# A change to a kernel

A Trainium2 kernel in raw Bass. Each change is traced through the code before it is run; then its result is given, and at the end why.

## The inputs

From the reference program:

~~~python
kernel_name = 'mk_lm_tower_d1_tok_ids256_r4_63e016'
~~~

The reference program's inputs, by name, type and shape:

~~~text
x: int32 [8, 512]
L0_tok_E0: float32 [25000, 75]
L0_tok_E1: float32 [25000, 75]
L0_tok_W0: float32 [75, 64]
L0_tok_b0: float32 [64]
L0_tok_W1: float32 [75, 64]
L0_tok_b1: float32 [64]
L0_tok_Wa: float32 [64, 1]
L0_tok_ba: float32 [1]
L0_attn_Q: float32 [8, 32, 64]
L0_attn_K: float32 [8, 32, 64]
L0_attn_VO: float32 [8, 64, 64]
L0_ffn_W1: float32 [64, 256]
L0_ffn_b1: float32 [256]
L0_ffn_Wg: float32 [256, 8]
L0_ffn_bg: float32 [8]
L0_ffn_Wd: float32 [8, 256, 64]
L0_ffn_bd: float32 [8, 64]
~~~

## The kernel

This version passes the check below. Parts that the changes do not touch are left out, as marked.

~~~python
from contextlib import ExitStack
import numpy as np
import concourse.bass as bass
from concourse import mybir
FP32 = mybir.dt.float32
FP32R = mybir.dt.float32r
INT32 = mybir.dt.int32
ALU = mybir.AluOpType
ACT = mybir.ActivationFunctionType
AX = mybir.AxisListType
B, T, C = 8, 512, 64
EMB = 75
H, R = 8, 32
HID, NE = 256, 8
P = 128
J = T // P
HG = P // R
G = H // HG
M = HID // P
NT = H * J
PAIRS = H // 2
PT = 2 * J
GR = 2 * PAIRS
QUAD = NT // GR
LEAD = 4
S_BANKS, ST_BANKS, SH_BANKS = 3, 2, 2
WARM = 1
P_BUFS = 2 * QUAD
VOW = 2 * C + 2
EW = C + 1
EPS = 1e-5
EXP_LN = "natural_log_exp_and_others"
GELU = "gelu_and_others"
QO, KO, FO, DO, WCOLS = 0, 256, 512, 768, 960
FIRST, LAST = -19, GR * B + 15
FIRST_KEYS = (1, 2)
BEFORE = (
    ("x_t", -8), ("vo30", 9), ("vo31", 9), ("y1", 16), ("e0_t", -14), ("e1_t", -14), ("vo00", 3), ("vo01", 3),
    ("p0", -13), ("p1", -13), ("row1", 0), ("x2_t", 12), ("vo10", 5), ("vo11", 5), ("k1", -2), ("vo20", 7), ("vo21", 7))
BEHIND = (
    ("x_t", -8), ("row1", 0), ("row2", 2), ("q0", -8), ("k0", -8), ("y2", 17), ("y3", 18), ("p0", -13), ("p1", -13),
    ("row3", 4), ("row0", -2), ("q1", -4), ("hid0", 13), ("hid1", 13), ("gate", 14), ("y0", 15))
OTHERS = {
    "gather": -18, "logits": -12, "alpha": -11, "blend": -11, "moments0": -10, "power0": -10, "normal0": -9, "xa": -9,
    "moments1": 10, "power1": 10, "normal1": 11, "route": 15, "out": 20}
OTHERS.update({f"{name}{h}": h - 6 for name in ("stackq", "stackk") for h in range(H)})
OTHERS.update({f"{name}{p}": 2 * p + at for name, at in (("parts", -2), ("shift", -2), ("ctx", 2), ("acc", 3)) for p in range(PAIRS)})
OTHERS.update({f"mix{j}": 16 + j for j in range(J)})
OTHERS.update({"ev0": 15, "ev1": 16, "ev2": 17, "ev3": 18})
WHEN = {**dict(BEFORE + BEHIND), **OTHERS}
MOVED = {("k1", 0): -2, ("row1", 0): 1, ("parts1", 0): 1, ("shift1", 0): 1}
MOVED.update({(f"stackk{h}", 0): 2 - h for h in range(H)})
MOVED.update({(name, 1): 5 for name in ("p0", "p1")})
MOVED.update({(name, 1): 4 for name in ("logits",)})
MOVED.update({(name, 1): 3 for name in ("alpha", "blend")})
MOVED.update({(name, 1): 2 for name in ("e0_t", "e1_t")})
MOVED.update({(name, 1): 3 for name in ("moments0", "power0", "normal0", "xa")})
MOVED.update({(name, 1): 2 for name in ("x_t", "q0", "k0")})
MOVED.update({("y0", B - 2): 2, ("y1", B - 2): 2, ("y2", B - 2): 1})
MOVED.update({(f"ev{j}", B - 2): 4 - j for j in range(J)})
MOVED.update({(f"mix{j}", B - 2): 3 for j in range(J)})
MOVED.update({(name, B - 1): -1 for name in ("moments1", "power1", "normal1", "x2_t", "hid0", "hid1", "gate", "route")})
SPARE = {("y0", B - 2): 0, ("y1", B - 2): 1, ("y2", B - 2): 2, ("y3", B - 2): 3,
         ("y0", B - 1): 4, ("y1", B - 1): 0, ("y2", B - 1): 1, ("y3", B - 1): 2,
         ("q1", 0): 3, ("k1", 0): 4}
ON_POOL = {B - 2: (0, 1, 2), B - 1: ()}
ON_DVE = ((B - 2, 3), (B - 1, 0), (B - 1, 1), (B - 1, 2), (B - 1, 3))
BR = 32
TWICE = ("p0", "p1", "row1", "x_t")
EARLY = (("p0", 1), ("p1", 1), ("row1", 0)) + tuple(("x_t", b) for b in range(B) if b != 1)
def due(s, name):
    return [b for b in range(B) if GR * b + WHEN[name] + MOVED.get((name, b), 0) == s]
def due_in(s, name, table):
    return [b for b in due(s, name) if ((name, b) in EARLY) == (table is BEFORE) or name not in TWICE]
def claims(s, table):
    return [(name, b) for name, _ in table for b in due_in(s, name, table)]
SLOTS = {(-4, 0): 1, (-4, 1): 2, (-4, 2): 1, (-3, 0): 1, (-3, 1): 1, (-3, 2): 1, (-2, 0): 1, (-1, 0): 1}
SLOTS.update({(s, q): n for s in range(3) for q, n in enumerate((1, 2, 1, 1, 1))})
SLOTS.update({(s, q): 1 for s in range(3, GR * B) for q in range(4)})
FIRST_TILE = {}
for _slot in sorted(SLOTS):
    FIRST_TILE[_slot] = sum(SLOTS[x] for x in sorted(SLOTS) if x < _slot)
def tiles(s, q):
    first = FIRST_TILE.get((s, q), 0)
    return [divmod(k, NT) for k in range(first, first + SLOTS.get((s, q), 0)) if k < NT * B]
CLAIMS = [use for s in range(FIRST, LAST) for table in (BEFORE, BEHIND) for use in claims(s, table) if use not in SPARE]
PLACE = {use: n for n, use in enumerate(CLAIMS)}
LINKS = {"alpha": 3, "ln1": 4, "ln2": 4, "gate": 7}
def lm_tower(nc, tokens, emb, emb_WB, wa_row, ba_col, weights, vo, vo_last, fb1, Wg, bg_bd, WdT, out):
    ctx = ExitStack()
    with ctx:
        def sb(name, shape, dt=FP32):
            return ctx.enter_context(nc.sbuf_tensor(name, shape, dt))
        def pb(name):
            return ctx.enter_context(nc.psum_tensor(name, [P, 512], FP32))
        def sem(name):
            return ctx.enter_context(nc.semaphore(name))
# ... lines 98 to 123 left out
        lsum = sb("lsum", [P, J])
        h_all = sb("h_all", [P, B, J, C])
        stats = [sb(f"stats{n}", [P, J, 6]) for n in range(2)]
        mv = [sb(f"mv{n}", [P, J, 2]) for n in range(2)]
# ... lines 128 to 133 left out
        raw_q = [sb(f"raw_q{g}", [P, 2, T], FP32R) for g in range(G)]
        raw_k = [sb(f"raw_k{g}", [P, 2, T], FP32R) for g in range(G)]
        qst = [sb(f"qst{n}", [3 * R + 2, H, T], FP32R) for n in range(2)]
        kst = [sb(f"kst{n}", [3 * R + 2, H, T], FP32R) for n in range(2)]
        neg_max = sb("neg_max", [P, NT])
        shift_s = [sb(f"shift_s{n}", [P, 2, PT], FP32R) for n in range(2)]
        shift_t = [sb(f"shift_t{n}", [2 * PT, P], FP32R) for n in range(2)]
        prob = sb("prob", [P, P_BUFS, T])
        ctx_s = [sb(f"ctx_s{n}", [P, T]) for n in range(2)]
        rden = sb("rden", [P, 2 * PAIRS, 2, 2])
        z = [sb(f"z{n}", [P, J, 2, C]) for n in range(2)]
        zsum = sb("zsum", [P, J, C])
        h1 = [sb(f"h1{n}", [P, J, C]) for n in range(2)]
        hid = [sb(f"hid{n}", [P, M, T]) for n in range(2)]
        bias = sb("bias", [2 * BR, NE * C], FP32R)
        share = sb("share", [2 * BR, P], FP32R)
        gl = sb("gl", [P, J, NE])
        gmax = sb("gmax", [P, J])
        gd = sb("gd", [P, J, NE])
        ge = sb("ge", [P, J, NE])
        gsum = sb("gsum", [P, J])
        gp = sb("gp", [P, J])
        geq = sb("geq", [P, J, NE])
        gtop = sb("gtop", [P, J])
        coef = [sb(f"coef{n}", [P, J, NE]) for n in range(2)]
        yb = sb("yb", [P, J, NE, C])
        yc = sb("yc", [P, NE, C])
        yw = [sb(f"yw{n}", [P, NE, C]) for n in range(2)]
        ysum = sb("ysum", [P, J, C])
        res = [sb(f"res{n}", [P, J, C]) for n in range(2)]
        s_ps = [pb(f"s_ps{n}") for n in range(S_BANKS)]
        st_ps = [pb(f"st_ps{n}") for n in range(ST_BANKS)]
        ctx_ps = pb("ctx_ps")
        sh_ps = [pb(f"sh_ps{n}") for n in range(SH_BANKS)]
        def bank(name, b):
            if (name, b) in SPARE:
                return (s_ps + st_ps)[SPARE[name, b]]
            return sh_ps[PLACE[name, b] % SH_BANKS]
        emb_loaded, w_loaded, vo_loaded, late_loaded = sem("emb_loaded"), sem("w_loaded"), sem("vo_loaded"), sem("late_loaded")
# ... lines 173 to 192 left out
        rden_ready, zsum_ready, acc_done = sem("rden_ready"), sem("zsum_ready"), sem("acc_done")
        gate_in, gate_exp, coef_ready = sem("gate_in"), sem("gate_exp"), sem("coef_ready")
        res_ready, out_stored = sem("res_ready"), [sem(f"out_stored{n}") for n in range(2)]
        mix_step, tail_step, tail_mixed = sem("mix_step"), sem("tail_step"), sem("tail_mixed")
        bias_ready = sem("bias_ready")
        link_sem = {name: sem(f"link_{name}") for name in LINKS}
        STACK = 6 * 16
        block = ctx.enter_context(nc.Block())
        def at_least(eng, sema, value):
            if value > 0:
                eng.wait_ge(sema, value)
        def stack_rows(eng, b, h, dst, src, slot, part):
            r = (h % HG) * R
            eng.dma_start(dst[b % 2][slot * R:(slot + 1) * R, h, :].bitcast(FP32),
                          src[h // HG][r:r + R, part, :].bitcast(FP32)).then_inc(stacked[h], 16)
        def stacks(h, n):
            return STACK * (n if h > 0 else n - 1)
        def stack_free(eng, b, h):
            at_least(eng, st_done, NT * (b - 2) + PT * (h // 2 + 1))
            at_least(eng, s_done, NT * (b - 1) + J * (h + 1))
        def stack_queries(eng, b, h):
            stack_free(eng, b, h)
            eng.wait_ge(high_ready[f"q{h // HG}"], b + 1)
            stack_rows(eng, b, h, qst, raw_q, 0, 0)
            stack_rows(eng, b, h, qst, raw_q, 2, 0)
            eng.wait_ge(emptied[f"q{h // HG}"], b + 1)
            stack_rows(eng, b, h, qst, raw_q, 1, 1)
        def stack_keys(eng, b, h):
            stack_free(eng, b, h)
            eng.wait_ge(high_ready[f"k{h // HG}"], b + 1)
            stack_rows(eng, b, h, kst, raw_k, 0, 0)
            stack_rows(eng, b, h, kst, raw_k, 1, 0)
            eng.wait_ge(emptied[f"k{h // HG}"], b + 1)
            stack_rows(eng, b, h, kst, raw_k, 2, 1)
        def store_shift(sp, b, p):
            sp.wait_ge(emptied[f"row{p}"], b + 1)
            at_least(sp, st_done, NT * (b - 2) + PT * (p + 1))
            for part in range(2):
                sp.dma_start(qst[b % 2][3 * R + part:3 * R + part + 1, 2 * p:2 * p + 2, :].bitcast(FP32).rearrange("o h (c q) -> o (h c) q", q=P),
                             shift_t[p % 2][part * PT:(part + 1) * PT, :].bitcast(FP32)).then_inc(shift_stored[p], 16)
        def mixed_before(b, j):
            return sum(k in ON_POOL.get(r, range(J)) for r in range(b + 1) for k in range(J if r < b else j))
        def store_out(sp, b):
            if b in ON_POOL:
                sp.wait_ge(res_ready, mixed_before(b, J))
                sp.wait_ge(tail_mixed, sum(row <= b for row, _ in ON_DVE))
            else:
                sp.wait_ge(res_ready, J * (b + 1))
            sp.dma_start(out[b, :, :].rearrange("(p j) c -> p (j c)", j=J), res[b % 2][:, :, :].rearrange("p j c -> p (j c)")).then_inc(out_stored[b % 2], 16)
        @block.sync
        def _(sp):
            sp.dma_start(idx[:, 0, :], tokens[0, :].rearrange("(p j) -> p j", j=J)).then_inc(idx_loaded, 16)
            sp.dma_start(emb_w[:, :, 0:C], emb_WB).then_inc(emb_loaded, 16)
            sp.dma_start(wa[:, :], wa_row.to_broadcast([EMB + 1, C])).then_inc(emb_loaded, 16)
            sp.dma_start(ba[:, :], ba_col).then_inc(emb_loaded, 16)
            for half_ in range(2):
                sp.dma_start(w_raw[half_ * C:(half_ + 1) * C, :], weights).then_inc(w_loaded, 16)
            sp.dma_start(idx[:, 1:B, :], tokens[1:B, :].rearrange("b (p j) -> p b j", j=J)).then_inc(idx_rest, 16)
            sp.dma_start(vo_raw[:, :, :], vo).then_inc(vo_loaded, 16)
            for half_ in range(2):
                sp.dma_start(vo_base[half_ * C:(half_ + 1) * C, :, :].rearrange("d p c -> d (p c)"), vo_last[half_:half_ + 1, :].to_broadcast([C, PAIRS * C])).then_inc(vo_loaded, 16)
            sp.dma_start(fb1_s[:, :], fb1).then_inc(late_loaded, 16)
            sp.dma_start(wg[:, :, :], Wg.rearrange("(m p) e -> p m e", p=P)).then_inc(late_loaded, 16)
            sp.dma_start(bg_bd_s[:, :], bg_bd.to_broadcast([P, NE + NE * C])).then_inc(late_loaded, 16)
            sp.dma_start(wd[:, :, :], WdT.rearrange("(m p) f -> p m f", p=P)).then_inc(late_loaded, 16)
            for s in range(FIRST, LAST):
                if s == -8:
                    for h in range(1, 6):
                        stack_queries(sp, 0, h)
                        if h not in FIRST_KEYS:
                            stack_keys(sp, 0, h)
                for p in range(1, PAIRS - 1):
                    if 0 in due(s, f"shift{p}"):
                        store_shift(sp, 0, p)
                if s == 1:
                    for h in range(6, H):
                        stack_queries(sp, 0, h)
                        stack_keys(sp, 0, h)
                for h in range(H):
                    for b in due(s, f"stackq{h}"):
                        if b > 0:
                            stack_queries(sp, b, h)
                    for b in due(s, f"stackk{h}"):
                        if b > 0:
                            stack_keys(sp, b, h)
                for p in range(PAIRS):
                    for b in due(s, f"shift{p}"):
                        if b > 0 or p == PAIRS - 1:
                            store_shift(sp, b, p)
                for b in due(s, "out"):
                    store_out(sp, b)
            for n in range(2):
                sp.wait_ge(out_stored[n], 16 * (B // 2))
        EMB_ALL, W_ALL, VO_ALL, LATE_ALL = 16 * 3, 16 * 2, 16 * 3, 16 * 4
        GP = nc.gpsimd
        def gather(pool, b):
            pool.wait_ge(idx_loaded if b == 0 else idx_rest, 16)
            at_least(pool, filled["e1_t"], b)
            for j in range(J):
                GP.indirect_dma_start(out=rows[b % 2][:, j, :], out_offset=None, in_=emb,
                                      in_offset=bass.IndirectOffsetOnAxis(ap=idx[:, b, j:j + 1], axis=0)
                                      ).then_inc(rows_loaded[j], 16)
        def mix_embeddings(eng, b):
            eng.wait_ge(alpha_ready, b + 1)
            ops = GP if b > 0 else nc.vector
            aflat = alpha[:, :, :].rearrange("p j n -> p (j n)").unsqueeze(2).to_broadcast([P, 2 * J, C])
            ops.tensor_tensor(lw[:, :, :], proj_s[:, :, :, 0:C].rearrange("p j n c -> p (j n) c"), aflat, ALU.mult).then_inc(mixed, 1)
            eng.wait_ge(mixed, b + 1)
            w4 = lw[:, :, :].rearrange("p (j n) c -> p j n c", n=2)
            ops.tensor_tensor(h_all[:, b, :, :], w4[:, :, 0, :], w4[:, :, 1, :], ALU.add).then_inc(h_ready, 1)
        def inverse_std(pool, b, n):
            pool.wait_ge(var_ready[n], b + 1)
            GP.tensor_tensor(rstd[n][:, :], var[n][:, :], half[:, :], ALU.pow).then_inc(rstd_ready[n], 1)
        def copy_x(pool, b):
            pool.wait_ge(link_sem["ln1"], LINKS["ln1"] * b + 3)
            at_least(pool, pv_done, NT // 2 * (b - 1))
            GP.tensor_copy(xa[b % 2][:, :, 0:C - 1], sq[0][:, :, 0:C - 1]).then_inc(xa_ready, 1)
        def accumulate_heads(eng, b, p):
            eng.wait_ge(emptied[f"vo{p}0"], b + 1)
            eng.wait_ge(emptied[f"vo{p}1"], b + 1)
            ops = GP if b < B - 1 or p < PAIRS - 1 else nc.vector
            zp = z[p % 2]
            at_least(eng, acc_done, PAIRS * b + p)
            ops.tensor_tensor(zsum[:, :, :], zp[:, :, 0, :], zp[:, :, 1, :], ALU.add).then_inc(zsum_ready, 1)
            eng.wait_ge(zsum_ready, PAIRS * b + p + 1)
            if p == 0:
                at_least(eng, res_ready, J * (b - 1))
                before = h_all[:, b, :, :]
            else:
                before = h1[b % 2][:, :, :]
            ops.tensor_tensor(h1[b % 2][:, :, :], before, zsum[:, :, :], ALU.add).then_inc(acc_done, 1)
        def mix(pool, b, j):
            if j not in ON_POOL.get(b, range(J)):
                return
            if b == B - 2 and j == 0:
                pool.wait_ge(xs_ready[1], B)
            pool.wait_ge(emptied[f"y{j}"], b + 1)
            pool.wait_ge(coef_ready, b + 1)
            before = mixed_before(b, j)
            k = 4 * before
            if j == 0:
                at_least(pool, out_stored[b % 2], 16 * (b // 2))
            at_least(pool, res_ready, before)
            cb = coef[b % 2][:, j, :].unsqueeze(2).to_broadcast([P, NE, C])
            GP.tensor_tensor(yc[:, :, :], yb[:, j, :, :], cb, ALU.mult).then_inc(mix_step, 1)
            pool.wait_ge(mix_step, k + 1)
            GP.tensor_tensor(yc[:, 0:4, :], yc[:, 0:4, :], yc[:, 4:8, :], ALU.add).then_inc(mix_step, 1)
            pool.wait_ge(mix_step, k + 2)
            GP.tensor_tensor(yc[:, 0:2, :], yc[:, 0:2, :], yc[:, 2:4, :], ALU.add).then_inc(mix_step, 1)
            pool.wait_ge(mix_step, k + 3)
            GP.tensor_tensor(yc[:, 0, :], yc[:, 0, :], yc[:, 1, :], ALU.add).then_inc(mix_step, 1)
            pool.wait_ge(mix_step, k + 4)
            GP.tensor_tensor(res[b % 2][:, j, :], yc[:, 0, :], h1[b % 2][:, j, :], ALU.add).then_inc(res_ready, 1)
        @block.gpsimd
        def _(pool):
            GP.memset(ident[:, :], 0.0).then_inc(ident_ready, 1)
            pool.wait_ge(ident_ready, 1)
            GP.affine_select(out=ident[:, :], in_=ident[:, :], compare_op=ALU.not_equal, fill=1.0, base=0,
                             pattern=[[-1, P]], channel_multiplier=1).then_inc(ident_ready, 1)
            GP.iota(rank[:, :], pattern=[[-1, NE]], base=NE, channel_multiplier=0,
                    allow_small_or_imprecise_dtypes=True).then_inc(const_ready, 1)
            GP.memset(half[:, :], -0.5).then_inc(const_ready, 1)
            pool.wait_ge(const_ready, 2)
            GP.memset(rows_t[C:EMB + 1, :, :], 1.0).then_inc(const_ready, 1)
            for s in range(FIRST, LAST):
                for b in due(s, "power1"):
                    inverse_std(pool, b, 1)
                for j in range(J):
                    for b in due(s, f"mix{j}"):
                        mix(pool, b, j)
                for b in due(s, "power0"):
                    inverse_std(pool, b, 0)
                for b in due(s, "xa"):
                    copy_x(pool, b)
                    if b == 0:
                        pool.wait_ge(xa_ready, 1)
                        for n in range(2):
                            GP.memset(kst[n][3 * R:3 * R + 2, :, :].bitcast(FP32), -1.0).then_inc(minus_ready, 1)
                            pool.wait_ge(minus_ready, n + 1)
                for p in range(PAIRS):
                    for b in due(s, f"acc{p}"):
                        if b < B - 1 or p < PAIRS - 1:
                            accumulate_heads(pool, b, p)
                for b in due(s, "blend"):
                    if b > 0:
                        mix_embeddings(pool, b)
                for b in due(s, "gather"):
                    gather(pool, b)
        AC = nc.scalar
        def exp_probs(act, b, t):
            act.wait_ge(st_done, NT * b + t + 1)
            at_least(act, pv_done, NT // 2 * b + t // 2 - P_BUFS // 2 + 1)
            AC.activation(prob[:, t % P_BUFS, :], st_ps[t % ST_BANKS][:, :], ACT.Exp, scale=-1.0).then_inc(p_done, 1)
        def rows_out(act, b, n):
            act.wait_ge(filled[f"e{n}_t"], b + 1)
            at_least(act, filled[f"p{n}"], b)
            AC.activation(rows_t[0:EMB, n, :], bank(f"e{n}_t", b)[0:EMB, :], ACT.Copy).then_inc(emptied[f"e{n}_t"], 1)
        def proj_out(act, b, n):
            act.wait_ge(filled[f"p{n}"], b + 1)
            at_least(act, mixed, b)
            AC.activation(proj_s[:, :, n, :], bank(f"p{n}", b)[:, 0:J * EW].rearrange("p (j c) -> p j c", c=EW), ACT.Copy).then_inc(emptied[f"p{n}"], 1)
        def alpha_weights(act, b):
            act.wait_ge(alpha_in, b + 1)
            AC.activation(alpha[:, :, :], logit[:, :, :], ACT.Exp).then_inc(alpha_exp, 1)
# ... lines 397 to 411 left out
        def direct_high_part(act, which):
            dst, scale = (qst, -1.0 / C ** 0.5) if which == "q" else (kst, 1.0)
            n = "qk".index(which)
            act.wait_ge(direct_done, n + 1)
            AC.activation(dst[0][0:3 * R, 0, :], st_ps[n][0:3 * R, :], ACT.Copy, scale=scale).then_inc(direct_high, 1)
        def first_shift_out(act):
            for d in range(2):
                act.wait_ge(first_turned, d + 1)
                src = bank("row0", 0) if d == 0 else ctx_ps
                ins = AC.activation(qst[0][3 * R:3 * R + 2, d, :], src[0:2, :], ACT.Copy)
                ins.then_inc(first_moved if d else emptied["row0"], 1)
        def row_out(act, b, p):
            act.wait_ge(filled[f"row{p}"], b + 1 if p else b)
            if p >= 2:
                at_least(act, shift_stored[p - 2], 32 * (b + 1 if p > 2 else b))
# ... lines 427 to 436 left out
        def gelu(act, b, m):
            act.wait_ge(filled[f"hid{m}"], b + 1)
            at_least(act, filled["y3"], b - 1)
            AC.activation(hid[b % 2][:, m, :], bank(f"hid{m}", b)[:, :], ACT.Gelu, bias=fb1_s[:, m:m + 1]).then_inc(emptied[f"hid{m}"], 1)
        def copy_experts(act, b, j):
            act.wait_ge(filled[f"y{j}"], b + 1)
            act.wait_ge(res_ready, mixed_before(b - 1, j + 1))
            AC.activation(yb[:, j, :, :].rearrange("p e c -> p (e c)"), bank(f"y{j}", b)[:, :], ACT.Copy).then_inc(emptied[f"y{j}"], 1)
        def gate_weights(act, b):
            act.wait_ge(gate_in, b + 1)
            AC.activation(ge[:, :, :], gd[:, :, :], ACT.Exp).then_inc(gate_exp, 1)
        @block.scalar
        def _(act):
            act.preload_act_table_set(EXP_LN)
            act.wait_ge(const_ready, 3)
            for s in range(FIRST, LAST):
# ... lines 453 to 500 left out
                        split_high(act, b, 0, which)
                        if b == 0 and which == "k":
                            for h in FIRST_KEYS:
                                stack_keys(act, b, h)
                for b in due(s, "q1"):
                    split_high(act, b, 1, "q")
                for n in range(2):
                    for b in due(s, f"p{n}"):
                        if b != 1:
                            proj_out(act, b, n)
                for b in due(s, "hid0"):
                    if b == 0:
                        act.wait_ge(late_loaded, LATE_ALL)
                    for m in range(M):
                        gelu(act, b, m)
                    act.preload_act_table_set(EXP_LN)
                for b in due(s, "gate"):
                    gate_weights(act, b)
        def links(dve, name, b, before=0):
            count = [before]
            def link(ins):
                count[0] += 1
                ins.then_inc(link_sem[name], 1)
                assert count[0] <= LINKS[name]
            def after():
                dve.wait_ge(link_sem[name], LINKS[name] * b + count[0])
            return link, after
        V = nc.vector
        def wide(small, n):
            return small.unsqueeze(2).to_broadcast([P, J, n])
        def row_max(dve, b, n):
            dve.wait_ge(s_done, NT * b + n + 1)
            V.tensor_reduce(neg_max[:, n:n + 1], s_ps[(NT * b + n) % S_BANKS][:, :], AX.X, ALU.min).then_inc(max_done, 1)
        def maxima(dve, s, q):
            for b, n in tiles(s, q):
                row_max(dve, b, n)
                if n % PT == PT - 1:
                    shift_parts(dve, b, n // PT)
        def logit_offsets(dve, b):
            link, after = links(dve, "alpha", b)
            dve.wait_ge(emptied["p0"], b + 1)
            dve.wait_ge(emptied["p1"], b + 1)
            logits = proj_s[:, :, :, C]
            link(V.tensor_reduce(lmax[:, :], logits, AX.X, ALU.max))
            after()
            at_least(dve, alpha_exp, b)
            V.tensor_tensor(logit[:, :, :], logits, wide(lmax[:, :], 2), ALU.subtract).then_inc(alpha_in, 1)
        def alpha_norm(dve, b):
            link, after = links(dve, "alpha", b, 1)
            dve.wait_ge(alpha_exp, b + 1)
            link(V.tensor_reduce(lsum[:, :], alpha[:, :, :], AX.X, ALU.add))
            after()
            link(V.reciprocal(lsum[:, :], lsum[:, :]))
            after()
            V.tensor_tensor(alpha[:, :, :], alpha[:, :, :], wide(lsum[:, :], 2), ALU.mult).then_inc(alpha_ready, 1)
        def source(b, n):
            return h_all[:, b, :, :] if n == 0 else h1[b % 2][:, :, :]
        def moments(dve, b, n):
            link, after = links(dve, f"ln{n + 1}", b)
            if n == 0:
                dve.wait_ge(h_ready, b + 1)
            else:
                dve.wait_ge(acc_done, PAIRS * (b + 1))
            for j in range(J):
                last = V.bn_stats(stats[n][:, j, :], source(b, n)[:, j, :])
            link(last)
            after()
            for j in range(J):
                last = V.bn_aggr(mv[n][:, j, :], stats[n][:, j, :])
            link(last)
            after()
            V.tensor_scalar(var[n][:, :], mv[n][:, :, 1], EPS, None, ALU.add).then_inc(var_ready[n], 1)
        def normalise(dve, b, n):
            link, after = links(dve, f"ln{n + 1}", b, 2)
            dve.wait_ge(rstd_ready[n], b + 1)
            if n == 0:
                at_least(dve, xa_ready, b)
            for j in range(J):
                last = V.tensor_scalar(sq[n][:, j, :], source(b, n)[:, j, :], mv[n][:, j, 0:1], rstd[n][:, j:j + 1], ALU.subtract, ALU.mult)
            link(last)
            after()
            at_least(dve, filled[("x_t", "x2_t")[n]], b)
            link(V.tensor_copy(xs[n][:, :, 0:C], sq[n][:, :, :]))
        def low_part(dve, b, n):
            links(dve, f"ln{n + 1}", b, 4)[1]()
            V.tensor_tensor(xs[n][:, :, C:2 * C], sq[n][:, :, :], xs[n][:, :, 0:C].bitcast(FP32), ALU.subtract).then_inc(xs_ready[n], 1)
        def split_low(dve, b, g, which):
            name = f"{which}{g}"
            raw, scale = (raw_q, -1.0 / C ** 0.5) if which == "q" else (raw_k, 1.0)
            dve.wait_ge(high_ready[name], b + 1)
            V.scalar_tensor_tensor(raw[g][:, 1, :], bank(name, b)[:, :], scale, raw[g][:, 0, :].bitcast(FP32), ALU.mult, ALU.subtract).then_inc(emptied[name], 1)
        def direct_low_part(dve, which):
            dst, slot, scale = (qst, 1, -1.0 / C ** 0.5) if which == "q" else (kst, 2, 1.0)
            n = "qk".index(which)
            low = dst[0][slot * R:(slot + 1) * R, 0, :]
            dve.wait_ge(direct_high, n + 1)
            V.scalar_tensor_tensor(low, st_ps[n][slot * R:(slot + 1) * R, :], scale, low.bitcast(FP32), ALU.mult, ALU.subtract).then_inc(direct_low, 1)
        def shift_parts(dve, b, p):
# ... lines 599 to 601 left out
            elif p >= 2:
                dve.wait_ge(filled[f"row{p - 2}"], b + 1 if p > 2 else b)
            else:
                at_least(dve, filled[f"row{p + 2}"], b)
# ... lines 606 to 609 left out
        def normalise_heads(dve, b, p, u):
            name = f"vo{p}{u}"
            dve.wait_ge(filled[name], b + 1)
            ps = bank(name, b)[:, 0:2 * VOW].rearrange("p (c w) -> p c w", w=VOW)
            own = rden[:, 2 * p + u, :, :]
            V.reciprocal(own, ps[:, :, 2 * C:2 * C + 2]).then_inc(rden_ready, 1)
            dve.wait_ge(rden_ready, 2 * (PAIRS * b + p) + u + 1)
            at_least(dve, acc_done, PAIRS * b + p - 1)
            V.tensor_tensor(z[p % 2][:, 2 * u:2 * u + 2, :, :], ps[:, :, 0:2 * C].rearrange("p c (h e) -> p c h e", e=C),
                            own.unsqueeze(3).to_broadcast([P, 2, 2, C]), ALU.mult).then_inc(emptied[name], 1)
        def gate_logits(dve, b):
            link, after = links(dve, "gate", b)
            dve.wait_ge(filled["gate"], b + 1)
            ps = bank("gate", b)[:, 0:J * NE].rearrange("p (j e) -> p j e", e=NE)
            V.tensor_tensor(gl[:, :, :], ps, bg_bd_s[:, 0:NE].unsqueeze(1).to_broadcast([P, J, NE]), ALU.add).then_inc(emptied["gate"], 1)
            dve.wait_ge(emptied["gate"], b + 1)
            link(V.tensor_reduce(gmax[:, :], gl[:, :, :], AX.X, ALU.max))
            after()
            V.tensor_tensor(gd[:, :, :], gl[:, :, :], wide(gmax[:, :], NE), ALU.subtract).then_inc(gate_in, 1)
        def rank_tops(dve, b):
            link, after = links(dve, "gate", b, 1)
            dve.wait_ge(gate_in, b + 1)
            link(V.tensor_scalar(geq[:, :, :], gd[:, :, :], 0.0, None, ALU.is_ge))
            after()
            link(V.tensor_tensor(geq[:, :, :], geq[:, :, :], rank[:, :].unsqueeze(1).to_broadcast([P, J, NE]), ALU.mult))
            after()
            link(V.tensor_reduce(gtop[:, :], geq[:, :, :], AX.X, ALU.max))
            after()
            link(V.tensor_tensor(geq[:, :, :], geq[:, :, :], wide(gtop[:, :], NE), ALU.is_equal))
        def route(dve, b):
            link, after = links(dve, "gate", b, 5)
            dve.wait_ge(gate_exp, b + 1)
            link(V.tensor_reduce(gsum[:, :], ge[:, :, :], AX.X, ALU.add))
            after()
            link(V.reciprocal(gp[:, :], gsum[:, :]))
            after()
            at_least(dve, res_ready, J * (b - 1))
            V.tensor_tensor(coef[b % 2][:, :, :], geq[:, :, :], wide(gp[:, :], NE), ALU.mult).then_inc(coef_ready, 1)
        def y_out(dve, b, j):
            dve.wait_ge(filled[f"y{j}"], b + 1)
            at_least(dve, res_ready, J * (b - 1) + j + 1)
            V.tensor_tensor(yb[:, j, :, :].rearrange("p e c -> p (e c)"), bank(f"y{j}", b)[:, :], bg_bd_s[:, NE:], ALU.add).then_inc(emptied[f"y{j}"], 1)
        def bias_rows(dve):
            V.memset(share[:, :].bitcast(FP32), 1.0 / BR).then_inc(bias_ready, 1)
            V.tensor_copy(bias[:, :], bg_bd_s[0:2 * BR, NE:]).then_inc(bias_ready, 1)
            dve.wait_ge(bias_ready, 2)
            low = bias[BR:2 * BR, :]
            V.tensor_tensor(low, bg_bd_s[BR:2 * BR, NE:], low.bitcast(FP32), ALU.subtract).then_inc(bias_ready, 1)
        def scale_experts(dve, b, j):
            k = ON_DVE.index((b, j))
            dve.wait_ge(filled[f"y{j}"], b + 1)
            dve.wait_ge(coef_ready, b + 1)
            dve.wait_ge(out_stored[b % 2], 16 * (b // 2))
            yk = yw[k % 2]
            V.tensor_tensor(yk[:, :, :], bank(f"y{j}", b)[:, :].rearrange("p (e c) -> p e c", c=C),
                            coef[b % 2][:, j, :].unsqueeze(2).to_broadcast([P, NE, C]), ALU.mult).then_inc(tail_step, 1)
            dve.wait_ge(tail_step, 2 * k + 1)
            V.tensor_reduce(ysum[:, k % J, :], yk[:, :, :].rearrange("p e c -> p c e"), AX.X, ALU.add).then_inc(tail_step, 1)
            dve.wait_ge(tail_step, 2 * k + 2)
            V.tensor_tensor(res[b % 2][:, j, :], ysum[:, k % J, :], h1[b % 2][:, j, :], ALU.add).then_inc(tail_mixed, 1)
        def head_values(dve):
            dve.wait_ge(vox_ready, 1)
            dve.wait_ge(vo_loaded, VO_ALL)
            dve.wait_ge(ident_ready, 2)
            for d in range(2):
                rows_ = slice(d * C, (d + 1) * C)
                V.tensor_tensor(vox[rows_, :, d * C:(d + 1) * C], vo_raw[rows_, :, :], vo_base[rows_, :, :], ALU.subtract).then_inc(vox_ready, 1)
                V.tensor_copy(vox[:, :, 2 * C + d:2 * C + d + 1], ident[:, (d + 1) * C - 1:(d + 1) * C].unsqueeze(1).to_broadcast([P, PAIRS, 1])).then_inc(vox_ready, 1)
        @block.vector
        def _(dve):
            for n in range(2):
                V.memset(xa[n][:, :, C - 1:C], 1.0).then_inc(ones_ready, 1)
# ... lines 682 to 684 left out
            dve.wait_ge(wa_ready, 1)
            V.tensor_reduce(wa_sum[:, :], wa_prod[:, :, :], AX.X, ALU.add).then_inc(wa_ready, 1)
            dve.wait_ge(wa_ready, 2)
            V.tensor_scalar(emb_w[:, :, C], wa_sum[:, :], ba[:, 0:1], None, ALU.add).then_inc(wa_ready, 1)
            dve.wait_ge(w_loaded, W_ALL)
            V.tensor_copy(w_hi[:, :], w_raw[:, :]).then_inc(w_split, 1)
            dve.wait_ge(w_split, 1)
            V.tensor_tensor(w_lo[:, :], w_raw[:, :], w_hi[:, :].bitcast(FP32), ALU.subtract).then_inc(w_split, 1)
            for s in range(FIRST, LAST):
                if 1 in due(s, "normal0"):
                    normalise(dve, 1, 0)
                    low_part(dve, 1, 0)
                for q in range(2):
                    maxima(dve, s, q)
                for b in due(s, "ev1"):
                    if b < B - 2:
                        y_out(dve, b, 1)
                for p in range(PAIRS):
                    for u in range(2):
                        for b in due(s, f"vo{p}{u}"):
                            normalise_heads(dve, b, p, u)
                for b in due(s, "k1"):
                    if b > 0:
                        split_low(dve, b, 1, "k")
                for q in range(2, QUAD):
                    maxima(dve, s, q)
                if 1 in due(s, "logits"):
                    logit_offsets(dve, 1)
                if 1 in due(s, "moments0"):
                    moments(dve, 1, 0)
                if s == -2:
                    for which in "qk":
                        split_low(dve, 0, 1, which)
                for b in due(s, "acc3"):
                    if b == B - 1:
                        accumulate_heads(dve, b, PAIRS - 1)
                for b in due(s, "e1_t"):
                    if b == 0:
                        dve.wait_ge(const_ready, 3)
                        dve.wait_ge(filled["e1_t"], 1)
                        V.tensor_copy(rows_t[0:EMB, 1, :], bank("e1_t", 0)[0:EMB, :]).then_inc(emptied["e1_t"], 1)
                        head_values(dve)
                for b in due(s, "route"):
                    rank_tops(dve, b)
                    route(dve, b)
                    if b == B - 2:
                        bias_rows(dve)
                    if b == B - 1:
                        for j in range(J):
                            scale_experts(dve, b, j)
                maxima(dve, s, QUAD)
                for b in due(s, "logits"):
                    if b != 1:
                        logit_offsets(dve, b)
                for b in due(s, "normal0"):
                    if b != 1:
                        normalise(dve, b, 0)
                        low_part(dve, b, 0)
                for b in due(s, "normal1"):
                    normalise(dve, b, 1)
                    low_part(dve, b, 1)
                for b in due(s, "moments1"):
                    moments(dve, b, 1)
                for b in due(s, "alpha"):
                    alpha_norm(dve, b)
                    if b < 1:
                        mix_embeddings(dve, b)
                for b in due(s, "moments0"):
                    if b != 1:
                        moments(dve, b, 0)
# ... lines 755 to 758 left out
                    for b in due(s, f"{which}0"):
                        split_low(dve, b, 0, which)
                for b in due(s, "q1"):
                    if b > 0:
                        split_low(dve, b, 1, "q")
                for b in due(s, "gate"):
                    if b == 0:
                        dve.wait_ge(late_loaded, LATE_ALL)
                        dve.wait_ge(const_ready, 2)
                    if b == B - 1:
                        scale_experts(dve, B - 2, J - 1)
                    gate_logits(dve, b)
                for j in (0, 2, 3):
                    for b in due(s, f"ev{j}"):
                        if b < B - 2:
                            y_out(dve, b, j)
        PE = nc.tensor
        claimed = []
        def claim(pe, name, b):
            if (name, b) in SPARE and b == 0:
                pe.wait_ge(direct_low, "qk".index(name[0]) + 1)
                return
            if (name, b) in SPARE:
                pe.wait_ge(max_done, NT * B)
                pe.wait_ge(p_done, NT * B)
                if b == B - 1 and name != "y0":
                    pe.wait_ge(emptied[f"y{int(name[1]) - 1}"], b)
                return
            n = PLACE[name, b]
            assert len(claimed) == n
# ... lines 789 to 802 left out
        def scores_t(pe, b, t):
            p, c, d = t // PT, (t % PT) // 2, t % 2
            h = 2 * p + d
            if b == 0 and t < 2:
                pe.wait_ge(first_moved if t else emptied["row0"], 1)
                pe.wait_ge(emptied["k1" if t else "q1"], 1)
            elif t % PT == 0:
                pe.wait_ge(shift_stored[p], 32 * (b + 1 if p else b))
            at_least(pe, p_done, NT * b + t - ST_BANKS + 1)
            PE.matmul(st_ps[t % ST_BANKS][:, :], kst[b % 2][:, h, c * P:(c + 1) * P], qst[b % 2][:, h, :],
# ... lines 813 to 824 left out
        def transposes(pe, name, b, pieces, rows_):
            claim(pe, name, b)
            for j, piece in enumerate(pieces):
                last = PE.transpose(bank(name, b)[0:rows_, j * P:(j + 1) * P], piece, ident[:, :])
            last.then_inc(filled[name], 1)
        def keep_warm(times):
            for _ in range(times):
                PE.matmul(ctx_ps[:, 0:P], ident[:, :], ident[:, :], start=True, stop=True)
# ... lines 833 to 849 left out
        def two_pass(out_ap, o, moving):
            PE.matmul(out_ap, w_hi[:, o:o + P], moving, start=True, stop=False)
            return PE.matmul(out_ap, w_lo[:, o:o + P], moving, start=False, stop=True)
        def project_qk(pe, b, g, which):
            name = f"{which}{g}"
            claim(pe, name, b)
            pe.wait_ge(emptied["x_t"], b + 1)
            two_pass(bank(name, b)[:, :], (QO if which == "q" else KO) + g * P, xt[0][:, :]).then_inc(filled[name], 1)
        def shift_row(pe, b, p):
            pe.wait_ge(shift_ready, PAIRS * b + p + 1)
            transposes(pe, f"row{p}", b, [shift_s[p % 2][:, :, :].bitcast(FP32).rearrange("p a t -> p (a t)")], 2 * PT)
        def direct_projection(pe, which):
            n = "qk".index(which)
            for part, (w, last) in enumerate(((w_hi, False), (w_lo, True))):
                o = DO + n * 3 * R
                ins = PE.matmul(st_ps[n][0:3 * R, :], w[:, o:o + 3 * R], xt[0][:, :], start=(part == 0), stop=last)
            ins.then_inc(direct_done, 1)
# ... lines 867 to 874 left out
        def score_slot(pe, s, q):
            for b, n in tiles(s, q):
                scores(pe, b, n)
        def project_out(pe, b, p, u):
            name = f"vo{p}{u}"
            claim(pe, name, b)
            pe.wait_ge(ctx_read, PAIRS * b + p + 1)
            for c in range(2):
                q = (2 * u + c) * P
                last = PE.matmul(bank(name, b)[:, c * VOW:(c + 1) * VOW], ctx_s[p % 2][:, q:q + P], vox[:, p, :], start=True, stop=True)
            last.then_inc(filled[name], 1)
        def hidden(pe, b, m):
            name = f"hid{m}"
            claim(pe, name, b)
            pe.wait_ge(emptied["x2_t"], b + 1)
            two_pass(bank(name, b)[:, :], FO + m * P, xt[1][:, :]).then_inc(filled[name], 1)
        def gate(pe, b):
# ... lines 892 to 899 left out
        def expert_bias(pe, b, j):
            name = f"y{j}"
            claim(pe, name, b)
            pe.wait_ge(bias_ready, 3)
            PE.matmul(bank(name, b)[:, :], share[:, :], bias[:, :], start=True, stop=False)
        def expert_part(pe, b, j, m):
# ... lines 906 to 909 left out
            if m == M - 1:
                last.then_inc(filled[name], 1)
        def experts(pe, b, j):
            for m in range(M):
                expert_part(pe, b, j, m)
        def next_layer_in(pe, b, n):
            pe.wait_ge(xs_ready[n], b + 1)
            transposes(pe, ("x_t", "x2_t")[n], b, [xs[n][:, j, :].bitcast(FP32) for j in range(J)], P)
        @block.tensor
        def _(pe):
            pe.wait_ge(ident_ready, 2)
            keep_warm(12)
            for s in range(FIRST, LAST):
# ... lines 923 to 945 left out
                for n in range(2):
                    if 1 in due(s, f"p{n}"):
                        embed_proj(pe, 1, n)
                if 0 in due(s, "row1"):
                    shift_row(pe, 0, 1)
                for u in range(2):
                    for b in due(s, f"vo0{u}"):
                        if b == 0 and u == 0:
                            pe.wait_ge(vox_ready, 5)
                        project_out(pe, b, 0, u)
                for b in due(s, "x2_t"):
                    next_layer_in(pe, b, 1)
                    if b == B - 1:
                        expert_bias(pe, B - 1, 3)
                        expert_part(pe, B - 2, 3, 0)
                for u in range(2):
                    for b in due(s, f"vo1{u}"):
                        project_out(pe, b, 1, u)
                for b in due(s, "k1"):
                    project_qk(pe, b, 1, "k")
                for u in range(2):
                    for b in due(s, f"vo2{u}"):
                        project_out(pe, b, 2, u)
                for q in range(2, QUAD):
                    score_slot(pe, s, q)
                    if -4 <= s < -1 and q == 2:
                        keep_warm(WARM)
                if 0 <= s < GR * B:
                    for t in range(2, QUAD):
                        scores_t(pe, s // GR, s % GR * QUAD + t)
                if 1 <= s <= GR * B:
                    for m in range(2):
                        context(pe, (s - 1) // GR, (s - 1) % GR * 2 + m)
                score_slot(pe, s, QUAD)
                for b in due_in(s, "x_t", BEHIND):
                    next_layer_in(pe, b, 0)
                for b in due(s, "row1"):
                    if b > 0:
                        shift_row(pe, b, 1)
                for b in due(s, "row2"):
                    shift_row(pe, b, 2)
                for which in "qk":
                    for b in due(s, f"{which}0"):
                        if b == 0 and which == "q":
                            pe.wait_ge(w_split, 2)
                            pe.wait_ge(emptied["x_t"], 1)
                            direct_projection(pe, "q")
                            direct_projection(pe, "k")
                        project_qk(pe, b, 0, which)
                        if b == 0 and which == "k":
                            keep_warm(3)
                for b in due(s, "y2"):
                    if b == B - 2:
                        expert_bias(pe, b, 2)
                    experts(pe, b, 2)
                    if b == B - 2:
                        expert_bias(pe, b, 3)
                        for j in range(3):
                            expert_bias(pe, B - 1, j)
                for b in due(s, "y3"):
                    if b != B - 2:
                        experts(pe, b, 3)
                for n in range(2):
                    for b in due_in(s, f"p{n}", BEHIND):
                        if b == 0 and n == 0:
                            pe.wait_ge(const_ready, 3)
                            pe.wait_ge(wa_ready, 3)
                        embed_proj(pe, b, n)
                        if b == 0 and n == 1:
                            keep_warm(28)
                for p in (3, 0):
                    for b in due(s, f"row{p}"):
                        if b == 0 and p == 0:
                            first_shift(pe)
                        else:
                            shift_row(pe, b, p)
                for b in due(s, "q1"):
# ... lines 1023 to 1034 left out
def kernel(x, L0_tok_E0, L0_tok_E1, L0_tok_W0, L0_tok_b0, L0_tok_W1, L0_tok_b1, L0_tok_Wa, L0_tok_ba,
# ... lines 1036 to 1041 left out
    VO = np.asarray(L0_attn_VO).reshape(PAIRS, 2, C, C)
# ... lines 1043 to 1057 left out
    aps = {n: nc.dram_tensor(n, v.shape, mybir.dt.from_np(v.dtype), kind="ExternalInput").ap() for n, v in arrays.items()}
    out = nc.dram_tensor("out", (B, T, C), FP32, kind="ExternalOutput").ap()
# ... lines 1060 to 1063 left out
~~~

## The check

Each version is built for the chip and then run in the instruction-level simulator with its race detector on. The run must end, and the outputs must be finite and agree with the reference within bounds. A version can fail by a data race, a semaphore race, a deadlock, NaN or inf, wrong values, a read of memory that it has not written, or a refusal by the build. The simulator fills memory that was never written with NaN and refuses most reads of bytes that still belong to an earlier tile.

## Change 1, to the kernel above

~~~diff
--- before.py
+++ after.py
@@ -26,6 +26,7 @@
 S_BANKS, ST_BANKS, SH_BANKS = 3, 2, 2
 WARM = 1
 P_BUFS = 2 * QUAD
+H1_BUFS = 3
 VOW = 2 * C + 2
 EW = C + 1
 EPS = 1e-5
@@ -36,17 +37,17 @@
 FIRST_KEYS = (1, 2)
 BEFORE = (
     ("x_t", -8), ("vo30", 9), ("vo31", 9), ("y1", 16), ("e0_t", -14), ("e1_t", -14), ("vo00", 3), ("vo01", 3),
-    ("p0", -13), ("p1", -13), ("row1", 0), ("x2_t", 12), ("vo10", 5), ("vo11", 5), ("k1", -2), ("vo20", 7), ("vo21", 7))
+    ("p0", -13), ("p1", -13), ("row1", 0), ("x2_t", 12), ("vo10", 5), ("vo11", 5), ("k1", -2), ("y3", 22), ("vo20", 7), ("vo21", 7))
 BEHIND = (
-    ("x_t", -8), ("row1", 0), ("row2", 2), ("q0", -8), ("k0", -8), ("y2", 17), ("y3", 18), ("p0", -13), ("p1", -13),
+    ("x_t", -8), ("row1", 0), ("row2", 2), ("q0", -8), ("k0", -8), ("y2", 17), ("p0", -13), ("p1", -13),
     ("row3", 4), ("row0", -2), ("q1", -4), ("hid0", 13), ("hid1", 13), ("gate", 14), ("y0", 15))
 OTHERS = {
     "gather": -18, "logits": -12, "alpha": -11, "blend": -11, "moments0": -10, "power0": -10, "normal0": -9, "xa": -9,
-    "moments1": 10, "power1": 10, "normal1": 11, "route": 15, "out": 20}
+    "moments1": 10, "power1": 10, "normal1": 11, "route": 15, "out": 24}
 OTHERS.update({f"{name}{h}": h - 6 for name in ("stackq", "stackk") for h in range(H)})
 OTHERS.update({f"{name}{p}": 2 * p + at for name, at in (("parts", -2), ("shift", -2), ("ctx", 2), ("acc", 3)) for p in range(PAIRS)})
-OTHERS.update({f"mix{j}": 16 + j for j in range(J)})
-OTHERS.update({"ev0": 15, "ev1": 16, "ev2": 17, "ev3": 18})
+OTHERS.update({"mix0": 16, "mix1": 17, "mix2": 18, "mix3": 24})
+OTHERS.update({"ev0": 15, "ev1": 16, "ev2": 17, "ev3": 22})
 WHEN = {**dict(BEFORE + BEHIND), **OTHERS}
 MOVED = {("k1", 0): -2, ("row1", 0): 1, ("parts1", 0): 1, ("shift1", 0): 1}
 MOVED.update({(f"stackk{h}", 0): 2 - h for h in range(H)})
@@ -56,9 +57,10 @@
 MOVED.update({(name, 1): 2 for name in ("e0_t", "e1_t")})
 MOVED.update({(name, 1): 3 for name in ("moments0", "power0", "normal0", "xa")})
 MOVED.update({(name, 1): 2 for name in ("x_t", "q0", "k0")})
+MOVED.update({(name, b): -4 for name in ("y3", "ev3", "out") for b in (B - 2, B - 1)})
 MOVED.update({("y0", B - 2): 2, ("y1", B - 2): 2, ("y2", B - 2): 1})
-MOVED.update({(f"ev{j}", B - 2): 4 - j for j in range(J)})
-MOVED.update({(f"mix{j}", B - 2): 3 for j in range(J)})
+MOVED.update({(f"ev{j}", B - 2): 19 - WHEN[f"ev{j}"] for j in range(J)})
+MOVED.update({(f"mix{j}", B - 2): 19 + j - WHEN[f"mix{j}"] for j in range(J)})
 MOVED.update({(name, B - 1): -1 for name in ("moments1", "power1", "normal1", "x2_t", "hid0", "hid1", "gate", "route")})
 SPARE = {("y0", B - 2): 0, ("y1", B - 2): 1, ("y2", B - 2): 2, ("y3", B - 2): 3,
          ("y0", B - 1): 4, ("y1", B - 1): 0, ("y2", B - 1): 1, ("y3", B - 1): 2,
@@ -143,7 +145,7 @@
         rden = sb("rden", [P, 2 * PAIRS, 2, 2])
         z = [sb(f"z{n}", [P, J, 2, C]) for n in range(2)]
         zsum = sb("zsum", [P, J, C])
-        h1 = [sb(f"h1{n}", [P, J, C]) for n in range(2)]
+        h1 = [sb(f"h1{n}", [P, J, C]) for n in range(H1_BUFS)]
         hid = [sb(f"hid{n}", [P, M, T]) for n in range(2)]
         bias = sb("bias", [2 * BR, NE * C], FP32R)
         share = sb("share", [2 * BR, P], FP32R)
@@ -316,18 +318,18 @@
             ops.tensor_tensor(zsum[:, :, :], zp[:, :, 0, :], zp[:, :, 1, :], ALU.add).then_inc(zsum_ready, 1)
             eng.wait_ge(zsum_ready, PAIRS * b + p + 1)
             if p == 0:
-                at_least(eng, res_ready, J * (b - 1))
+                at_least(eng, res_ready, J * (b - H1_BUFS + 1))
                 before = h_all[:, b, :, :]
             else:
-                before = h1[b % 2][:, :, :]
-            ops.tensor_tensor(h1[b % 2][:, :, :], before, zsum[:, :, :], ALU.add).then_inc(acc_done, 1)
+                before = h1[b % H1_BUFS][:, :, :]
+            ops.tensor_tensor(h1[b % H1_BUFS][:, :, :], before, zsum[:, :, :], ALU.add).then_inc(acc_done, 1)
         def mix(pool, b, j):
             if j not in ON_POOL.get(b, range(J)):
                 return
             if b == B - 2 and j == 0:
                 pool.wait_ge(xs_ready[1], B)
             pool.wait_ge(emptied[f"y{j}"], b + 1)
-            pool.wait_ge(coef_ready, b + 1)
+            pool.wait_ge(coef_ready, b + 1 if j < 3 else b + 2)
             before = mixed_before(b, j)
             k = 4 * before
             if j == 0:
@@ -342,7 +344,7 @@
             pool.wait_ge(mix_step, k + 3)
             GP.tensor_tensor(yc[:, 0, :], yc[:, 0, :], yc[:, 1, :], ALU.add).then_inc(mix_step, 1)
             pool.wait_ge(mix_step, k + 4)
-            GP.tensor_tensor(res[b % 2][:, j, :], yc[:, 0, :], h1[b % 2][:, j, :], ALU.add).then_inc(res_ready, 1)
+            GP.tensor_tensor(res[b % 2][:, j, :], yc[:, 0, :], h1[b % H1_BUFS][:, j, :], ALU.add).then_inc(res_ready, 1)
         @block.gpsimd
         def _(pool):
             GP.memset(ident[:, :], 0.0).then_inc(ident_ready, 1)
@@ -357,7 +359,7 @@
             for s in range(FIRST, LAST):
                 for b in due(s, "power1"):
                     inverse_std(pool, b, 1)
-                for j in range(J):
+                for j in (3, 0, 1, 2):
                     for b in due(s, f"mix{j}"):
                         mix(pool, b, j)
                 for b in due(s, "power0"):
@@ -510,6 +512,7 @@
                             proj_out(act, b, n)
                 for b in due(s, "hid0"):
                     if b == 0:
+                        act.preload_act_table_set(GELU)
                         act.wait_ge(late_loaded, LATE_ALL)
                     for m in range(M):
                         gelu(act, b, m)
@@ -554,7 +557,7 @@
             after()
             V.tensor_tensor(alpha[:, :, :], alpha[:, :, :], wide(lsum[:, :], 2), ALU.mult).then_inc(alpha_ready, 1)
         def source(b, n):
-            return h_all[:, b, :, :] if n == 0 else h1[b % 2][:, :, :]
+            return h_all[:, b, :, :] if n == 0 else h1[b % H1_BUFS][:, :, :]
         def moments(dve, b, n):
             link, after = links(dve, f"ln{n + 1}", b)
             if n == 0:
@@ -666,7 +669,7 @@
             dve.wait_ge(tail_step, 2 * k + 1)
             V.tensor_reduce(ysum[:, k % J, :], yk[:, :, :].rearrange("p e c -> p c e"), AX.X, ALU.add).then_inc(tail_step, 1)
             dve.wait_ge(tail_step, 2 * k + 2)
-            V.tensor_tensor(res[b % 2][:, j, :], ysum[:, k % J, :], h1[b % 2][:, j, :], ALU.add).then_inc(tail_mixed, 1)
+            V.tensor_tensor(res[b % 2][:, j, :], ysum[:, k % J, :], h1[b % H1_BUFS][:, j, :], ALU.add).then_inc(tail_mixed, 1)
         def head_values(dve):
             dve.wait_ge(vox_ready, 1)
             dve.wait_ge(vo_loaded, VO_ALL)
@@ -703,6 +706,9 @@
                     for u in range(2):
                         for b in due(s, f"vo{p}{u}"):
                             normalise_heads(dve, b, p, u)
+                for b in due(s, "ev3"):
+                    if b < B - 2:
+                        y_out(dve, b, 3)
                 for b in due(s, "k1"):
                     if b > 0:
                         split_low(dve, b, 1, "k")
@@ -724,6 +730,10 @@
                         dve.wait_ge(filled["e1_t"], 1)
                         V.tensor_copy(rows_t[0:EMB, 1, :], bank("e1_t", 0)[0:EMB, :]).then_inc(emptied["e1_t"], 1)
                         head_values(dve)
+                for b in due(s, "normal0"):
+                    if b != 1:
+                        normalise(dve, b, 0)
+                        low_part(dve, b, 0)
                 for b in due(s, "route"):
                     rank_tops(dve, b)
                     route(dve, b)
@@ -736,10 +746,6 @@
                 for b in due(s, "logits"):
                     if b != 1:
                         logit_offsets(dve, b)
-                for b in due(s, "normal0"):
-                    if b != 1:
-                        normalise(dve, b, 0)
-                        low_part(dve, b, 0)
                 for b in due(s, "normal1"):
                     normalise(dve, b, 1)
                     low_part(dve, b, 1)
@@ -768,7 +774,7 @@
                     if b == B - 1:
                         scale_experts(dve, B - 2, J - 1)
                     gate_logits(dve, b)
-                for j in (0, 2, 3):
+                for j in (0, 2):
                     for b in due(s, f"ev{j}"):
                         if b < B - 2:
                             y_out(dve, b, j)
@@ -963,6 +969,9 @@
                         project_out(pe, b, 1, u)
                 for b in due(s, "k1"):
                     project_qk(pe, b, 1, "k")
+                for b in due(s, "y3"):
+                    if b < B - 2:
+                        experts(pe, b, 3)
                 for u in range(2):
                     for b in due(s, f"vo2{u}"):
                         project_out(pe, b, 2, u)
@@ -1003,7 +1012,7 @@
                         for j in range(3):
                             expert_bias(pe, B - 1, j)
                 for b in due(s, "y3"):
-                    if b != B - 2:
+                    if b == B - 1:
                         experts(pe, b, 3)
                 for n in range(2):
                     for b in due_in(s, f"p{n}", BEHIND):
~~~

### Trace

1. Diff in order.
- `H1_BUFS = 3` is added.
- `y3` moves from `BEHIND` at 18 to `BEFORE` at 22, between `k1` and `vo20`. `out` goes 20 to 24, `mix3` 19 to 24, `ev3` 18 to 22.
- `MOVED` pulls `y3`, `ev3`, `out` back by 4 for rows 6 and 7, and rewrites the row 6 `ev`/`mix` offsets.
- `h1` has three buffers, indexed `b % H1_BUFS` in accumulate, source, mix and scale. The p == 0 wait becomes `J * (b - H1_BUFS + 1)`.
- `mix` with j = 3 waits `coef_ready` b+2. Pool's loop order is (3, 0, 1, 2).
- ACT gains a GELU preload at row 0.
- DVE: `y_out(b, 3)` moves before `split_low` of k1; `normal0` moves before `route` and before slot 4 of the maxima.
- PE: `experts(b, 3)` for b < 6 moves after k1; the old place keeps only b = 7.

2. Schedule numbers. Row 6: y3 = 48+22-4 = 66, out = 68, every ev = 67, mix0..3 = 67..70. These equal the old values (ev 15+j+4-j, mix 16+j+3). The later `MOVED.update` overwrites the -4 of `("ev3", 6)` with 19-22 = -3, giving 67 again. Row 7: y3 = 74, ev3 = 74, out = 76; LAST is 79, so the loops reach 76. `mix3` of row 7 falls at 80, outside the loop, but `ON_POOL[7]` is empty, so nothing is lost. Row 5: y3 62, mix3 64, out 64.

3. Does PE's claim order match `PLACE`? y3(b) at 8b+22 shares its step with k1(b+3) at 8(b+3)-2. Table order is k1, y3, vo20; PE code order is k1, y3, vo2. At that step `BEHIND` holds row0(b+3) and gate(b+1), both later in PE. At y3(5), step 62, k1 and row0 do not exist, leaving y3 then gate(6). Rows 6 and 7 are in `SPARE` and take no place. `assert len(claimed) == n` therefore sees matching numbers.

4. Can the two shared banks lock? Take b = 2, step 38. Step 37 ends with hid0(3), hid1(3). k1(5) reuses hid0's bank and y3(2) reuses hid1's; both are emptied by ACT's `gelu` of step 37. That gelu waits `filled["y3"]` for b-1 = 2, met by y3(0) and y3(1) (steps 22, 30). DVE at step 38 serves y3 before k1 while PE issues k1 before y3, but y3's bank is not k1's, so PE need not wait for `split_low` to fill y3. Then row0(5) takes k1's bank and gate(3) takes y3's; DVE empties both in its early part of step 38. Part of claim is left out, its place-by-place wait among it, and no cycle appears in this order.

5. Is `hid` kept alive for the later y3? hid[b%2] is next written by gelu(b+2), step 8b+29 (one earlier for row 7), which waits filled y3 >= b+1, that is y3(b). For b = 7 it waits 6, given by y3(5). This closes it.

6. yb[:, 3]: `y_out(b, 3)` waits `J*(b-1)+3+1` = 4b, which is mix3(b-1), Pool step 8b+16, ahead of DVE step 8b+22. mix3(b) waits `emptied["y3"]` b+1. Row 6's `copy_experts` waits `mixed_before(5, j+1)` = 21 for j = 0, reached by mix0(5); a j = 3 copy would need 24, reached at Pool step 64.

7. Is Pool's res_ready count still in (row, j) order? Step 8b+24 is mix0's step for row b+1. With loop order (3, 0, 1, 2), mix3(b) precedes mix0(b+1). Row 1's mix3: before = 7, k = 28, wait res_ready 7; mix0(2): before = 8, k = 32. mix3(5): before = 23; mix0(6) at 67: before = 24. The old loop order would have inverted them; the new one agrees with the counts.

8. coef: mix3(b) waits b+2, so route(b+1), step 8b+23. Could that route wait for mix3(b)? It waits `res_ready` J*b, ending at mix3(b-1). The chain is mix3(b-1), route(b+1), mix3(b), route(b+2): no cycle. For b = 5 the wait is 7, given by route(6) at step 63. The buffer coef[b%2] is rewritten by route(b+2), which waits J*(b+1), including mix3(b). For b = 7 it waits 24, all rows 0..5.

9. h1: acc0(b) at 8b+3 waits J*(b-2), the mixes of rows up to b-3, precisely the former tenant of h1[b%3]. For b = 3: 4, mix3(0) at Pool step 24, acc0(3) at 27. For b = 7: 20, mix3(4) at step 56, acc0 at 59. Rows 5, 6, 7 use buffers 2, 0, 1, so the DVE tail reads of rows 6 and 7 have no later overwriter. Moments and normalise of row b precede route(b) and thus the mixes that free the buffer. Every printed index was changed to `% H1_BUFS`. The extra buffer is 1024 bytes per partition; the whole sum cannot be formed from printed lines.

10. res and SP. store_out(b) at 8b+24 waits 4(b+1). mix0(b+2) waits `out_stored[b % 2]` 16*((b+2)//2), at 8b+32, after the store is issued. In that SP step the stack and shift DMAs precede out, so SP blocking on mix3(b) needs DVE route step 8b+23 and y_out step 8b+22. Stacks run two steps ahead of the scores, so those steps use stacks SP has already issued. Row 7's scale_experts waits out_stored[1] >= 48, from rows 1, 3, 5; out(5) is at 64.

11. normal0 moved up. Row 4, step 23: rstd_ready comes from Pool power0 at step 22, fed by moments0 of DVE step 22. `xa_ready` >= 4 comes from copy_x(3), step 15; `filled["x_t"]` >= 4 from x_t(3), step 16. All lie before step 23. Link order on ln1 stays moments(b), then normalise(b), since moments0(b) is one step earlier. Row 1 keeps its own early call, and `b != 1` prevents a double. Row 0 runs at -9 after moments0 at -10. Route touches none of sq, xs or rstd. No cross-wait is created.

12. GELU preload: an ACT table load before gelu, with EXP_LN restored after the row's gelu loop. The Trainium skill says a load copies a set into the active tables, so a repeat costs time only. The ACT lines 453 to 500 are left out, but nothing printed lies between this load and gelu except a wait.

13. PE late part: y3(7) at 74 is still called once. y3(6) was not called by either version's y3 loops; its `expert_part(pe, B - 2, 3, 0)` and `scale_experts(dve, B - 2, J - 1)` stay at 67 and 69. `expert_bias(B-1, 3)` waits emptied y2 >= 7: six by `y_out`, the seventh by row 6's copy (call site left out), unchanged by the diff.

14. Forecast: no fault was found. The riskiest access is mix3's read of h1, coef and yb a row late; it is closed by the `J * (b - H1_BUFS + 1)` wait, route's `J * (b - 1)` wait and y_out's `J * (b - 1) + j + 1` wait. Residual risk lies in the partly unseen claim and ACT ordering. A pass is expected.

Verdict before the run: it passes the check (chance of passing: 90 in 100).

### Result

The version passed the check. It also gave the right result on a Trainium2 chip.

## Why change 1 passed

A near version deadlocked:

~~~text
DeadlockException: Deadlock detected!
simulate(): machine quiescent with 22 timeline(s) still parked — deadlock:
  core 0 I-1276: parked on SemWait { wait: SyncWait { sync_type: semaphore, id: 222, ant_name: Some("res_ready"), wait_mode: sem_ge_imm, wait_value: Some(4), wait_reg: None }, receive_overhead_ns: 35 }
  core 0 I-2375: parked on SemWait { wait: SyncWait { sync_type: semaphore, id: 212, ant_name: Some("st_done"), wait_mode: sem_ge_imm, wait_value: Some(111), wait_reg: None }, receive_overhead_ns: 4 }
[cut]
~~~

From that version to this one:

~~~diff
--- before.py
+++ after.py
@@ -360,5 +360,5 @@
                 for b in due(s, "power1"):
                     inverse_std(pool, b, 1)
-                for j in range(J):
+                for j in (3, 0, 1, 2):
                     for b in due(s, f"mix{j}"):
                         mix(pool, b, j)
@@ -513,4 +513,5 @@
                 for b in due(s, "hid0"):
                     if b == 0:
+                        act.preload_act_table_set(GELU)
                         act.wait_ge(late_loaded, LATE_ALL)
                     for m in range(M):
~~~

The place most easily broken is Pool's order at the step where two rows meet. `"mix3": 24` puts mix3(0) at step 24, and mix0(1) falls at 8 + 16 = 24 too. mix0(1) computes `before = mixed_before(b, j)` = 4 and runs `at_least(pool, res_ready, before)`. Only mix0(0), mix1(0) and mix2(0) have raised `res_ready` by then, so the fourth increment must come from mix3(0) on the same in-order queue. `for j in (3, 0, 1, 2):` issues mix3(0) first, and the same holds up to mix3(4) and mix0(5) at step 56.

The near version has `for j in range(J):`, so mix0(1) stands in front of the only instruction that can supply the fourth increment. Its message has I-1276 parked on `res_ready` with `wait_value: Some(4)`. That is likely mix0(1); the message names no engine, and other printed waits, such as `store_out` for row 0, also ask for 4. The wait on `st_done` 111 fits `exp_probs` of row 3, t = 14 (32·3 + 14 + 1), likely a follower.

The deciding rule comes from the code: a queue cannot wait for an increment it issues later. The one-row delay is otherwise held by three `h1` buffers with `J * (b - H1_BUFS + 1)`, and by route's `J * (b - 1)`.

The trace in hindsight. Step 7 decided it: it put mix3(b) and mix0(b+1) on step 8b+24, gave the counts 7 and 8 for row 1's mix3 and row 2's mix0, and said that the old order "would have inverted them", which is the near version's deadlock. Steps 8 and 9 close the coef and `h1` reuse.



Step 3's "both later in PE" rests, for gate, on a call that is left out. Steps 4 and 12 also lean on left-out claim and ACT lines, and step 13 on the unprinted call for row 6's copy. The result settles these doubts for this version: it passed in the simulator, and gave the right result on the chip.

To carry over. When one stage of a row is delayed into the next row's step on the same engine, check that the issue order inside that step follows the counts its semaphore waits assume; here mix3 of row b has to precede mix0 of row b+1.
